# A change to a kernel

A Trainium2 kernel in Tile for eight cores. Each change is traced through the code before it is run; then its result is given, and at the end why.

## The inputs

From the reference program:

~~~python
kernel_name = 'mk_decoder_postln_d1_seqx_r4_14c534'
~~~

The reference program's inputs, by name, type and shape, before any split over the cores:

~~~text
x: bfloat16 [4, 512, 256]
ctx_1024: bfloat16 [4, 512, 256]
L0_attn_Wq: bfloat16 [256, 128]
L0_attn_Wk: bfloat16 [256, 128]
L0_attn_Wg1: bfloat16 [256, 16]
L0_attn_Wg2: bfloat16 [16, 128]
L0_attn_Wv: bfloat16 [256, 256]
L0_attn_Wg: bfloat16 [256, 256]
L0_attn_bg: bfloat16 [256]
L0_attn_Wo: bfloat16 [256, 256]
L0_xattn_W_q: bfloat16 [256, 256]
L0_xattn_W_k: bfloat16 [256, 256]
L0_xattn_W_v: bfloat16 [256, 256]
L0_xattn_W_o: bfloat16 [256, 256]
L0_xattn_b_o: bfloat16 [256]
L0_ffn_W_r: bfloat16 [256, 256]
L0_ffn_W_k: bfloat16 [256, 256]
L0_ffn_W_v: bfloat16 [256, 256]
L0_ffn_mu_r: bfloat16 [256]
L0_ffn_mu_k: bfloat16 [256]
~~~

## The kernel

This version passes the check below. Parts that the changes do not touch are left out, as marked.

~~~python
import numpy as np
import concourse.bass as bass
import concourse.tile as tile
from concourse import mybir
from concourse.libnrt import PhysicalAddress, get_dma_mask_from_physical, logical_to_physical_core_id
BF = mybir.dt.bfloat16
F32 = mybir.dt.float32
ACTF = mybir.ActivationFunctionType
ALU = mybir.AluOpType
AX = mybir.AxisListType
GROUPS = [list(range(8))]
def input_shard_spec():
    b = (("core_a", "core_b"), None, None)
    return {"x": b, "ctx_1024": b}
def _consts():
    p = np.arange(128)
    ident = np.eye(128)
    ones = np.ones((128, 128))
    ones128 = np.full((128, 128), 1.0 / 128.0)
    later = (p[:, None] > p[None, :]).astype(np.float64)
    ind = (p[:, None] // 8 == np.arange(16)[None, :]).astype(np.float64)
    bd = (p[:, None] // 8 == np.arange(256)[None, :] // 16).astype(np.float64)
    return np.concatenate([ident, ones, ones128, later, ind, bd], axis=1)
def _np_bf16(a):
    import ml_dtypes
    return np.ascontiguousarray(a).astype(ml_dtypes.bfloat16)
def kernel(tc: tile.TileContext, ins: dict, outs: list) -> None:
    nc = tc.nc
    out = outs[0]
    cst_d = nc.inline_tensor(_np_bf16(_consts()), name="cst_tab")
    qm = (np.arange(128)[:, None] // 16 == np.arange(8)[None, :]).astype(np.float64)
    qmask_d = nc.inline_tensor(_np_bf16(np.repeat(qm[:, :, None], 128, axis=2)), name="qmask_tab")
    core = np.zeros((8, 128, 1))
    core[1::2] = 1.0
    core_d = nc.inline_tensor(core.astype(np.float32), name="core_tab")
    from contextlib import ExitStack
    V, A, G = nc.vector, nc.scalar, nc.gpsimd
    mm = nc.tensor.matmul
    with ExitStack() as es:
        sb = es.enter_context(tc.sbuf_pool(name="sb", bufs=1))
        ps2 = es.enter_context(tc.psum_pool(name="ps2", bufs=2))
        ps = es.enter_context(tc.psum_pool(name="ps", bufs=3))
        psa = es.enter_context(tc.psum_pool(name="psa", bufs=1))
        def S(shape, dt, name):
            return sb.tile(shape, dt, name=name)
        def P2(shape, name, dt=F32):
            return ps2.tile(shape, dt, name=name, tag="big")
        def P1(shape, name, dt=F32):
            return ps.tile(shape, dt, name=name, tag="one")
        def PA(shape, name, dt=F32):
            return psa.tile(shape, dt, name=name, tag="av")
        es.enter_context(tc.manual_schedule())
        todo = []
        def at(t, fn, *a):
            todo.append((t, len(todo), fn, a))
        epsc = S([128, 1], F32, "epsc")
        eps8 = S([128, 1], F32, "eps8")
        c40 = S([128, 1], F32, "c40")
        zero = S([128, 128], BF, "zero")
# ... lines 60 to 66 stand in the diff
        V.memset(eps8[:], 8e-5)
        V.memset(c40[:], 40.0)
        V.memset(zero[:], 0.0)
        V.memset(recv[:], 0.0)
        x_d, c_d = ins["x"], ins["ctx_1024"]
        cst = S([128, 784], BF, "cst")
        xo = S([128, 2, 256], BF, "xo")
        xp = S([128, 2, 256], BF, "xp")
        ctx = S([128, 4, 256], BF, "ctx")
        flag = S([128, 1], F32, "flag")
        def wload(eng, name, cols, key):
            t = S([128, 2, cols], BF, name)
            eng.dma_start(out=t[:], in_=ins[key][:, :].rearrange("(n p) c -> p n c", p=128))
            return t
        def bload(eng, name, key):
            t = S([128, 256], BF, name)
            eng.dma_start(out=t[:], in_=ins[key][None, :].to_broadcast((128, 256)))
            return t
        wv = wload(nc.scalar, "wv", 256, "L0_attn_Wv")
        nc.scalar.dma_start(out=cst[:, 0:128], in_=cst_d[:, 0:128])
        nc.scalar.dma_start(out=wg1[:, :, 0:16], in_=ins["L0_attn_Wg1"][:, :].rearrange("(n p) c -> p n c", p=128))
        nc.scalar.dma_start(out=wg2[0:16, :], in_=ins["L0_attn_Wg2"][:, :])
        nc.scalar.preload_act_table_set("natural_log_exp_and_others")
        pid = nc.sync.partition_id()
        half = pid % 2
        nc.sync.dma_start(out=xo[:], in_=x_d[0, bass.ds(half * 256, 256), :].rearrange("(n p) c -> p n c", p=128))
        nc.sync.dma_start(out=xp[:], in_=x_d[0, 0:256, :].rearrange("(n p) c -> p n c", p=128))
        wk = wload(nc.sync, "wk", 128, "L0_attn_Wk")
        wq = wload(nc.sync, "wq", 128, "L0_attn_Wq")
        nc.sync.dma_start(out=flag[:], in_=core_d[bass.ds(pid, 1), :, :].rearrange("a p c -> p (a c)"))
        wg = wload(nc.sync, "wg", 256, "L0_attn_Wg")
        bg = bload(nc.sync, "bg", "L0_attn_bg")
        nc.sync.dma_start(out=ctx[:], in_=c_d[0].rearrange("(n p) c -> p n c", p=128))
        xwk = wload(nc.sync, "xwk", 256, "L0_xattn_W_k")
        xwv = wload(nc.sync, "xwv", 256, "L0_xattn_W_v")
        wo = wload(nc.sync, "wo", 256, "L0_attn_Wo")
        xwq = wload(nc.sync, "xwq", 256, "L0_xattn_W_q")
        bo = bload(nc.sync, "bo", "L0_xattn_b_o")
        xwo = wload(nc.sync, "xwo", 256, "L0_xattn_W_o")
        fwr = wload(nc.sync, "fwr", 256, "L0_ffn_W_r")
# ... lines 107 to 109 left out
        qmask = S([128, 8, 128], BF, "qmask")
        nc.gpsimd.dma_start(out=cst[:, 128:784], in_=cst_d[:, 128:784])
        with nc.allow_non_contiguous_dma(reason="256 two-byte values each"):
            nc.gpsimd.dma_start(out=mu[:, 0, :], in_=ins["L0_ffn_mu_r"].rearrange("(n p) -> p n", p=128))
            nc.gpsimd.dma_start(out=mu[:, 1, :], in_=ins["L0_ffn_mu_k"].rearrange("(n p) -> p n", p=128))
        nc.gpsimd.dma_start(out=qmask[:], in_=qmask_d[:, :, :])
        ident = cst[:, 0:128]
        ones = cst[:, 128:256]
# ... lines 118 to 120 left out
        bdm = cst[:, 528:784]
        va = S([128, 4, 16, 17], BF, "va")
        G.memset(va[:, :, :, 16:17], 1.0)
        def transpose(dst, src):
            nc.tensor.transpose(dst, src, ident)
        psum = {}
        def tsl(T):
            return slice(T * 128, (T + 1) * 128)
        def transposes(src, j, name):
            pt = psum[name] = P1([128, 2, 256], name, BF)
            for i in range(2):
                for c in range(2):
                    transpose(pt[:, c, i * 128 : (i + 1) * 128], src[:, j + i, c * 128 : (c + 1) * 128])
        wvc = S([128, 2, 256], BF, "wvc")
        wvm = S([128, 32], F32, "wvm")
        wvr = S([128, 2, 16, 16, 8], BF, "wvr")
        def head_means():
            V.tensor_reduce(wvm[:], wv[:].rearrange("p c (h v) -> p (c h) v", v=16), AX.X, ALU.add)
            V.tensor_scalar(wvm[:], wvm[:], 1.0 / 16.0, None, ALU.mult)
        def centre(c):
            V.tensor_tensor(
                wvc[:, c, :].rearrange("p (h v) -> p h v", v=16),
                wv[:, c, :].rearrange("p (h v) -> p h v", v=16),
                wvm[:, 16 * c : 16 * c + 16].unsqueeze(2).to_broadcast((128, 16, 16)),
                ALU.subtract,
            )
        def replicate(eng, c, b):
            eng.tensor_copy(
                out=wvr[:, c, 8 * b : 8 * b + 8],
                in_=wvc[:, c, :].rearrange("p (h v) -> p v h", v=16)[:, 8 * b : 8 * b + 8, :].unsqueeze(3).to_broadcast((128, 8, 16, 8)),
            )
        wg1T = S([128, 256], BF, "wg1T")
        wgg = S([128, 2, 128], BF, "wgg")
        def g1t():
            p = psum["g1"] = P1([128, 256], "g1p", BF)
            for c in range(2):
                transpose(p[:, c * 128 : (c + 1) * 128], wg1[:, c, :])
        def g12():
            p = psum["g12"] = P1([128, 2, 128], "ggp")
            for c in range(2):
                mm(p[:, c, :], lhsT=wg1T[:, c * 128 : (c + 1) * 128], rhs=wg2[:], start=True, stop=True)
        xoT = S([128, 2, 256], BF, "xoT")
        xpT = S([128, 2, 256], BF, "xpT")
        qkT = S([128, 2, 256], BF, "qkT")
        ga = S([128, 2, 128], F32, "ga")
# ... lines 166 to 182 stand in the diff
            G.memset(gz[:, :, 0:1], 0.0)
            G.tensor_copy(out=gz[:, :, 1:128], in_=g[:, 1, 1:128].unsqueeze(1).to_broadcast((128, 8, 127)))
        vrs = S([128, 2, 2, 8, 128], BF, "vrs")
        u = S([128, 2, 2, 8, 128], BF, "u")
        st = S([128, 2, 2, 8, 128], BF, "st")
        w = S([128, 2, 2, 8, 128], BF, "w")
        def values(name, T, b, j0=0, n=8):
            vr = psum[name] = P2([128, n, 128], name)
            for j in range(n):
                for c in range(2):
                    mm(vr[:, j, :], lhsT=wvr[:, c, 8 * b + j0 + j].rearrange("p h k -> p (h k)"), rhs=xoT[:, c, tsl(T)], start=c == 0, stop=c == 1)
        def vcopy(name, T, b):
            A.copy(out=vrs[:, T, b], in_=psum[name][:])
        def umul(eng, T, b, j0=0, n=8, name=None):
            src = psum[name][:] if name else vrs[:, T, b, j0 : j0 + n]
            eng.tensor_tensor(u[:, T, b, j0 : j0 + n], src, qkT[:, 0, tsl(T)].unsqueeze(1).to_broadcast((128, n, 128)), ALU.mult)
        def wmul(eng, T, b, j0=0, n=8):
            eng.tensor_tensor(w[:, T, b, j0 : j0 + n], st[:, T, b, j0 : j0 + n], qkT[:, 1, tsl(T)].unsqueeze(1).to_broadcast((128, n, 128)), ALU.mult)
        def scan(T, b, j, n=1):
            V.tensor_tensor_scan(
                st[:, T, b, j : j + n, :].rearrange("p j f -> p (j f)"),
                g[:, T, :] if n == 1 else gz[:, 0:n, :].rearrange("p j f -> p (j f)"),
                u[:, T, b, j : j + n, :].rearrange("p j f -> p (j f)"),
                0.0,
                ALU.mult,
                ALU.add,
            )
        def scans(T, b, j0, j1):
            for j in range(j0, j1):
                scan(T, b, j)
        at(2.6, head_means)
        at(3.5, centre, 0)
        at(3.5, g1t)
        at(3.9, lambda: V.tensor_copy(out=wg1T[:], in_=psum["g1"][:]))
        at(4.0, replicate, G, 0, 0)
        at(4.1, centre, 1)
        at(4.3, g12)
        at(4.45, replicate, V, 1, 0)
        at(4.5, transposes, xo, 0, "xoTp")
        at(5.0, lambda: V.tensor_copy(out=wgg[:], in_=psum["g12"][:]))
        at(5.0, replicate, G, 0, 1)
# ... lines 224 to 255 stand in the diff
        vt = S([128, 3, 256], BF, "vt")
        er = S([128, 3, 128], F32, "er")
        kt = S([128, 3, 128], BF, "kt")
        dec = S([128, 2, 128], F32, "dec")
        qd = S([128, 3, 128], BF, "qd")
        bds = S([128, 2, 256], BF, "bds")
        def tokens(name, w_, pool):
            p = psum[name] = pool([128, 3, 128], name)
            for i, (a, n) in enumerate(tm):
                for c in range(2):
                    mm(p[:, i, :], lhsT=(xoT, xpT)[a][:, c, tsl(n)], rhs=w_[:, c, :], start=c == 0, stop=c == 1)
        def tvalues(i):
            a, n = tm[i]
            p = psum["vp%d" % i] = P1([128, 256], "vp")
            for c in range(2):
                mm(p[:], lhsT=(xoT, xpT)[a][:, c, tsl(n)], rhs=wvc[:, c, :], start=c == 0, stop=c == 1)
        def tvcopy(i):
            p = psum["vp%d" % i]
            if tm[i][0]:
                A.activation(vt[:, i, :], p[:], ACTF.Copy, scale=flag[:])
            else:
                A.copy(out=vt[:, i, :], in_=p[:])
        def tgates_a():
            A.activation(gt[:], psum["kt"][:], ACTF.Abs)
            A.activation(gt[:], gt[:], ACTF.Exp, scale=-1.0)
            A.activation(gt[:], gt[:], ACTF.Ln, bias=1.0)
        def tgates_b():
            V.scalar_tensor_tensor(ltok[:], psum["kt"][:], 0.0, gt[:], ALU.min, ALU.subtract)
        def suffix():
            rp = psum["rp"] = P1([128, 3, 128], "rp")
            mm(rp[:, 0, :], lhsT=later, rhs=ltok[:, 0, :], start=True, stop=False)
            mm(rp[:, 0, :], lhsT=ones, rhs=ltok[:, 1, :], start=False, stop=True)
            mm(rp[:, 1, :], lhsT=later, rhs=ltok[:, 1, :], start=True, stop=True)
            mm(rp[:, 2, :], lhsT=later, rhs=ltok[:, 2, :], start=True, stop=True)
        def states():
            stp = psum["st"] = P1([128, 2, 256], "stp")
            mm(stp[:, 0, :], lhsT=kt[:, 0, :], rhs=vt[:, 0, :], start=True, stop=False)
            mm(stp[:, 0, :], lhsT=kt[:, 1, :], rhs=vt[:, 1, :], start=False, stop=True)
            mm(stp[:, 1, :], lhsT=kt[:, 2, :], rhs=vt[:, 2, :], start=True, stop=True)
        def decay(T):
            V.tensor_tensor_scan(dec[:, T, :], g[:, T, :], zero[:], 1.0, ALU.mult, ALU.add)
# ... lines 297 to 328 stand in the diff
        def gate_mm(T):
            zp = psum["z"] = P1([128, 256], "zp")
            for c in range(2):
                mm(zp[:], lhsT=xoT[:, c, tsl(T)], rhs=wg[:, c, :], start=c == 0, stop=False)
            mm(zp[:], lhsT=ones128, rhs=bg[:], start=False, stop=True)
        def gate_a(T):
            A.activation(zc[:, T, :], psum["z"][:], ACTF.Relu, bias=c40[:])
            A.activation(ez[:, T, :], zc[:, T, :], ACTF.Exp, scale=-1.0, bias=c40[:])
        def gate_b(T):
            A.activation(ez[:, T, :], ez[:, T, :], ACTF.Ln, bias=1.0)
# ... lines 339 to 352 stand in the diff
        qbds = S([128, 2, 2, 8, 128], BF, "qbds")
        mvs, rss = {}, {}
        def ln_stats(yp, name):
            st6 = S([128, 6], F32, name + "6")
            mvs[name] = S([128, 2], F32, name + "mv")
            V.bn_stats(out=st6[:], in_=yp)
            V.bn_aggr(out=mvs[name][:], in_=st6[:])
        def ln_rs(name):
            rs = rss[name] = S([128, 1], F32, name + "rs")
            A.activation(rs[:], mvs[name][:, 1:2], ACTF.Ln, bias=epsc[:])
            A.activation(rs[:], rs[:], ACTF.Exp, scale=-0.5)
        def ln_out(yp, name, dst):
            V.tensor_scalar(dst, yp, mvs[name][:, 0:1], rss[name][:], ALU.subtract, ALU.mult)
        def transpose_tile(src, name):
            pt = psum[name] = P1([128, 2, 128], name, BF)
            for c in range(2):
                transpose(pt[:, c, :], src[:, c * 128 : (c + 1) * 128])
        sqs = S([128, 2, 256], F32, "sqs")
        ss = S([128, 2, 16], F32, "ss")
        ogs = S([128, 2, 256], F32, "ogs")
        ogn = S([128, 2, 256], BF, "ogn")
        ogT = S([128, 2, 2, 128], BF, "ogT")
        x1T = S([128, 2, 2, 128], BF, "x1T")
        qs = S([128, 2, 2, 128], BF, "qs")
        def o_mm(T):
            op = psum["o%d" % T] = P1([128, 256], "op")
            opv = op[:].rearrange("p (h v) -> p h v", v=16)
            mm(op[:], lhsT=qd[:, T, :], rhs=bds[:, T, :], start=True, stop=False, skip_group_check=True)
            if T == 1:
                mm(op[:], lhsT=qd[:, 2, :], rhs=bds[:, 0, :], start=False, stop=False, skip_group_check=True)
            for b in range(2):
                for j in range(8):
                    mm(opv[:, :, 8 * b + j], lhsT=w[:, T, b, j, :], rhs=ind, start=False, stop=True, skip_group_check=True)
        def o_sq(T):
            op = psum["o%d" % T]
            A.activation(sqs[:, T, :], op[:], ACTF.Square)
        def o_sum(T):
            V.tensor_reduce(ss[:, T, :], sqs[:, T, :].rearrange("p (h v) -> p h v", v=16), AX.X, ALU.add)
            V.tensor_tensor(ogs[:, T, :], psum["o%d" % T][:], gate[:, T, :], ALU.mult)
        def o_rs(T):
            A.activation(ss[:, T, :], ss[:, T, :], ACTF.Ln, scale=1.0 / 16.0, bias=eps8[:])
            A.activation(ss[:, T, :], ss[:, T, :], ACTF.Exp, scale=-0.5)
        def o_norm(T):
            V.tensor_tensor(
                ogn[:, T, :].rearrange("p (h v) -> p h v", v=16),
                ogs[:, T, :].rearrange("p (h v) -> p h v", v=16),
                ss[:, T, :].unsqueeze(2).to_broadcast((128, 16, 16)),
                ALU.mult,
            )
        def y1_mm(T):
            yp = psum["y1%d" % T] = P1([128, 256], "y1")
            mm(yp[:], lhsT=ident, rhs=xo[:, T, :], start=True, stop=False)
            for c in range(2):
                mm(yp[:], lhsT=ogT[:, T, c, :], rhs=wo[:, c, :], start=False, stop=c == 1)
        def q_mm(T):
            qp = psum["q%d" % T] = P1([128, 2, 128], "qp")
            for d in range(2):
                for c in range(2):
                    mm(qp[:, d, :], lhsT=xwq[:, c, d * 128 : (d + 1) * 128], rhs=x1T[:, T, c, :], start=c == 0, stop=c == 1)
        def q_bd(T, d):
            V.tensor_tensor(qbds[:, T, d], qmask[:], qs[:, T, d, :].unsqueeze(1).to_broadcast((128, 8, 128)), ALU.mult)
        def evac(copy, dst, name):
            copy(out=dst, in_=psum[name][:])
        def tail(T, copy, times):
            n = "t%d" % T
            steps = [
                (o_mm, T),
                (o_sq, T),
                (o_sum, T),
                (o_rs, T),
                (o_norm, T),
                (transpose_tile, ogn[:, T, :], n + "og"),
                (evac, copy, ogT[:, T], n + "og"),
                (y1_mm, T),
                (lambda: ln_stats(psum["y1%d" % T][:], n + "l1"),),
                (ln_rs, n + "l1"),
                (lambda: ln_out(psum["y1%d" % T][:], n + "l1", x1s[:, T, :]),),
                (transpose_tile, x1s[:, T, :], n + "x1"),
                (evac, copy, x1T[:, T], n + "x1"),
                (q_mm, T),
                (evac, copy, qs[:, T], "q%d" % T),
                (q_bd, T, 0),
                (q_bd, T, 1),
            ]
# ... lines 437 to 451 stand in the diff
            p = psum["kc"] = P1([128, 512], "kcp")
            for c in range(2):
                mm(p[:], lhsT=xwk[:, c, d * 128 : (d + 1) * 128], rhs=ctxT[:, c, :], start=c == 0, stop=c == 1)
        def vc_mm(k):
            p = psum["vc%d" % k] = P1([128, 256], "vcp")
            for c in range(2):
                mm(p[:], lhsT=ctxT[:, c, k * 128 : (k + 1) * 128], rhs=xwv[:, c, :], start=c == 0, stop=c == 1)
# ... lines 459 to 473 stand in the diff
        wvT = S([128, 2, 256], BF, "wvT")
        fT = S([128, 2, 2, 256], BF, "fT")
        def mu_prep():
            G.tensor_copy(out=muf[:], in_=mu[:])
            G.tensor_scalar(omu[:], muf[:], -1.0, 1.0, ALU.mult, ALU.add)
        def f_tr(i, wf):
            pt = psum["f%d" % i] = P1([128, 2, 256], "fwt", BF)
            for d in range(2):
                for c in range(2):
                    transpose(pt[:, c, d * 128 : (d + 1) * 128], wf[:, d, c * 128 : (c + 1) * 128])
        def f_scale(i):
# ... lines 485 to 493 stand in the diff
                at(t + 0.7, f_scale, i)
        units = [(T, d, k) for T in (1, 0) for d in range(2) for k in range(4)]
        pts = {}
        def scores(n):
            T, d, k = units[n]
            scp = psum["s%d" % n] = P2([128, 8, 128], "scp")
            for hh in range(2):
                mm(scp[:, 4 * hh : 4 * hh + 4, :], lhsT=kcT[:, d, k * 128 : (k + 1) * 128], rhs=qbds[:, T, d, 4 * hh : 4 * hh + 4, :], start=True, stop=True)
        def expo(n):
            pts[n] = sb.tile([128, 8, 128], BF, name="pt", tag="pt", bufs=4)
            A.activation(pts[n][:], psum["s%d" % n][:], ACTF.Exp, scale=0.25)
        def av(n):
            T, d, k = units[n]
            if d + k == 0:
# ... lines 508 to 520 stand in the diff
        def a_norm(T):
            avp = psum["av%d" % T]
            V.reciprocal(rc[:, T, :], avp[:, :, 16])
            V.tensor_tensor(at_[:, T, :].rearrange("p (h v) -> p h v", v=16), avp[:, :, 0:16], rc[:, T, :].unsqueeze(2).to_broadcast((128, 16, 16)), ALU.mult)
        def y2_a(T):
            y2 = psum["y2%d" % T] = P1([128, 256], "y2")
            mm(y2[:], lhsT=ident, rhs=x1s[:, T, :], start=True, stop=False)
            mm(y2[:], lhsT=ones128, rhs=bo[:], start=False, stop=False)
        def y2_b(T):
            for c in range(2):
                mm(psum["y2%d" % T][:], lhsT=atT[:, T, c, :], rhs=xwo[:, c, :], start=False, stop=c == 1)
        def finish(T, times):
            n = "t%d" % T
            steps = [
                (a_norm, T),
                (transpose_tile, at_[:, T, :], n + "at"),
                (evac, V.tensor_copy, atT[:, T], n + "at"),
                (y2_a, T),
                (y2_b, T),
                (lambda: ln_stats(psum["y2%d" % T][:], n + "l2"),),
                (ln_rs, n + "l2"),
                (lambda: ln_out(psum["y2%d" % T][:], n + "l2", x2[:, T, :]),),
                (transpose_tile, x2[:, T, :], n + "x2"),
                (evac, V.tensor_copy, x2T[:, :, 1 + T * 128 : 129 + T * 128], n + "x2"),
            ]
# ... lines 546 to 555 stand in the diff
        y3 = S([128, 2, 256], F32, "y3")
# ... lines 557 to 585 stand in the diff
            V.tensor_tensor(y3[:, T, :], psum["fo%d" % T][:], er_[:, T, :], ALU.mult)
# ... lines 587 to 624 stand in the diff
        def send(arm, to, dst, src, sem):
            me = phys(arm, arm.logical % 8)
            pa = PhysicalAddress.from_phys(phys(arm, to), node_id=arm.node_id_4)
            cc.remote_dma(dst, src, remote_sem=sem, pid=pa.pnc, routing_id=pa.rid, dma_engine_mask=get_dma_mask_from_physical(me, phys(arm, to)))
        def incs(arm, senders, to):
            return sum(get_dma_mask_from_physical(phys(arm, r), phys(arm, to)).bit_count() for r in senders)
        ov = out[:, :, :].rearrange("b (h t p) c -> t p (b h) c", h=2, p=128)
        def exchange_last():
            G.tensor_copy(out=lastc[:], in_=x2T[:, :, 256])
            for arm in tc.SwitchCoreId([mybir.EngineType.Pool]):
                r = arm.logical % 8
                if r % 2 == 0:
                    send(arm, r + 1, recv[:], lastc[:], cc.sems[0])
                else:
                    cc.wait_inc(cc.sems[0], incs(arm, [r - 1], r), acquire=[recv[:]])
        def gather(T):
# ... lines 641 to 654 stand in the diff
~~~

## The check

Each version is built for the chip and then run in the instruction-level simulator with its race detector on. The run must end, and the outputs must be finite and agree with the reference within bounds. A version can fail by a data race, a semaphore race, a deadlock, NaN or inf, wrong values, a read of memory that it has not written, or a refusal by the build. The simulator fills memory that was never written with NaN and refuses most reads of bytes that still belong to an earlier tile. Tile gives a tile its slot at its first write; tiles of one tag take their slots in the order in which the code first writes them, while other ready work may be reordered; a deadlock over slots is found when the kernel is built.

## Change 1, to the kernel above

~~~diff
--- before.py
+++ after.py
@@ -60,7 +60,7 @@
         wg1 = S([128, 2, 128], BF, "wg1")
         wg2 = S([128, 128], BF, "wg2")
         recv = S([128, 2], BF, "recv")
-        every = S([128, 2, 8, 256], BF, "every")
+        every = [S([128, 8, 256], BF, f"every{T}") for T in range(2)]
         V.memset(wg1[:], 0.0)
         V.memset(wg2[:], 0.0)
         V.memset(epsc[:], 1e-5)
@@ -166,17 +166,19 @@
         lown = S([128, 2, 128], F32, "lown")
         g = S([128, 2, 128], F32, "g")
         gz = S([128, 8, 128], F32, "gz")
-        def lanes(name, w_):
-            p = psum[name] = P1([128, 256], name)
-            for c in range(2):
-                mm(p[:], lhsT=w_[:, c, :], rhs=xoT[:, c, :], start=c == 0, stop=c == 1)
+        def lanes(name, w_, T):
+            p = psum[name, T] = P1([128, 128], name)
+            for c in range(2):
+                mm(p[:], lhsT=w_[:, c, :], rhs=xoT[:, c, tsl(T)], start=c == 0, stop=c == 1)
+        def lcopy(name, i, T):
+            A.copy(out=qkT[:, i, tsl(T)], in_=psum[name, T][:])
         def gates_a(T):
-            A.activation(ga[:, T, :], psum["kg"][:, tsl(T)], ACTF.Abs)
+            A.activation(ga[:, T, :], psum["kg", T][:], ACTF.Abs)
             A.activation(ga[:, T, :], ga[:, T, :], ACTF.Exp, scale=-1.0)
         def gates_b(T):
             A.activation(ga[:, T, :], ga[:, T, :], ACTF.Ln, bias=1.0)
         def gates_c(T):
-            V.scalar_tensor_tensor(lown[:, T, :], psum["kg"][:, tsl(T)], 0.0, ga[:, T, :], ALU.min, ALU.subtract)
+            V.scalar_tensor_tensor(lown[:, T, :], psum["kg", T][:], 0.0, ga[:, T, :], ALU.min, ALU.subtract)
         def gates_d(T):
             A.activation(g[:, T, :], lown[:, T, :], ACTF.Exp, scale=1.0 / 16.0)
         def gates_rep():
@@ -224,32 +226,32 @@
         at(5.1, transposes, xp, 0, "xpTp")
         at(5.15, lambda: A.copy(out=xoT[:, :, 128:256], in_=psum["xoTp"][:, :, 128:256]))
         at(5.4, lambda: V.tensor_copy(out=xoT[:, :, 0:128], in_=psum["xoTp"][:, :, 0:128]))
-        at(5.5, lambda: A.copy(out=xpT[:], in_=psum["xpTp"][:]))
-        at(5.6, replicate, V, 1, 1)
-        at(5.7, lanes, "kg", wgg)
-        at(6.1, lanes, "k", wk)
-        at(6.3, gates_a, 1)
-        at(6.6, values, "vr10a", 1, 0, 0, 4)
-        at(6.9, lambda: A.copy(out=qkT[:, 0, :], in_=psum["k"][:]))
-        at(7.1, gates_b, 1)
-        at(7.4, gates_c, 1)
-        at(7.6, umul, V, 1, 0, 0, 4, "vr10a")
-        at(7.7, gates_d, 1)
-        at(8.1, values, "vr10b", 1, 0, 4, 4)
-        at(8.2, gates_rep)
-        at(8.3, scans, 1, 0, 0, 4)
-        at(9.7, umul, V, 1, 0, 4, 4, "vr10b")
-        at(10.6, scans, 1, 0, 4, 8)
-        at(9.0, values, "vr11", 1, 1)
-        at(10.4, vcopy, "vr11", 1, 1)
-        at(11.0, lanes, "q", wq)
-        at(11.6, lambda: A.copy(out=qkT[:, 1, :], in_=psum["q"][:]))
-        at(11.4, umul, G, 1, 1, 4, 4)
-        at(12.0, umul, V, 1, 1, 0, 4)
-        at(12.6, wmul, G, 1, 0)
-        at(13.0, scan, 1, 1, 0, 4)
-        at(14.5, scan, 1, 1, 4, 4)
-        at(16.2, wmul, V, 1, 1)
+        at(5.45, lambda: V.tensor_copy(out=xpT[:], in_=psum["xpTp"][:]))
+        at(5.6, lanes, "kg", wgg, 1)
+        at(5.7, lanes, "k", wk, 1)
+        at(5.8, replicate, V, 1, 1)
+        at(5.85, values, "vr10a", 1, 0, 0, 4)
+        at(5.9, gates_a, 1)
+        at(6.4, lcopy, "k", 0, 1)
+        at(6.5, gates_b, 1)
+        at(6.9, gates_c, 1)
+        at(7.0, umul, V, 1, 0, 0, 4, "vr10a")
+        at(7.1, gates_d, 1)
+        at(7.3, values, "vr10b", 1, 0, 4, 4)
+        at(7.5, gates_rep)
+        at(7.8, scans, 1, 0, 0, 4)
+        at(8.9, umul, V, 1, 0, 4, 4, "vr10b")
+        at(9.7, scans, 1, 0, 4, 8)
+        at(8.2, values, "vr11", 1, 1)
+        at(9.1, vcopy, "vr11", 1, 1)
+        at(10.0, lanes, "q", wq, 1)
+        at(10.6, lcopy, "q", 1, 1)
+        at(10.4, umul, G, 1, 1, 4, 4)
+        at(11.1, umul, V, 1, 1, 0, 4)
+        at(11.6, wmul, G, 1, 0)
+        at(12.0, scan, 1, 1, 0, 4)
+        at(14.0, scan, 1, 1, 4, 4)
+        at(15.5, wmul, V, 1, 1)
         tm = [(1, 0), (1, 1), (0, 0)]
         gt = S([128, 3, 128], F32, "gt")
         ltok = S([128, 3, 128], BF, "ltok")
@@ -297,32 +299,37 @@
         def qdecay():
             G.tensor_tensor(qd[:, 0:2, :], dec[:], qkT[:, 1, :].rearrange("p (t f) -> p t f", t=2), ALU.mult)
             G.tensor_scalar(qd[:, 2, :], qd[:, 1, :], dec[:, 0, 127:128], None, ALU.mult)
-        at(7.5, tokens, "kt", wgg, P1)
-        at(8.2, tgates_a)
-        at(9.65, tgates_b)
-        at(10.3, suffix)
-        at(10.8, tokens, "kp", wk, PA)
-        at(11.1, lambda: A.activation(er[:], psum["rp"][:], ACTF.Exp, scale=1.0 / 16.0))
+        at(6.9, tokens, "kt", wgg, P1)
+        at(7.6, tgates_a)
+        at(8.85, tgates_b)
+        at(9.2, suffix)
+        at(9.6, tokens, "kp", wk, PA)
+        at(10.2, lambda: A.activation(er[:], psum["rp"][:], ACTF.Exp, scale=1.0 / 16.0))
         for i in range(3):
-            at(11.3 + i * 0.3, tvalues, i)
-            at(11.9 + i * 0.4, tvcopy, i)
-        at(12.5, lambda: V.tensor_tensor(kt[:], psum["kp"][:], er[:], ALU.mult))
-        at(13.3, states)
-        at(14.3, lambda: V.tensor_tensor(bds[:], psum["st"][:], bdm.unsqueeze(1).to_broadcast((128, 2, 256)), ALU.mult))
-        at(12.9, gates_a, 0)
-        at(13.3, gates_b, 0)
-        at(13.7, gates_c, 0)
-        at(13.8, gates_d, 0)
-        at(14.2, decay, 1)
-        at(14.4, decay, 0)
-        at(14.7, qdecay)
-        at(13.0, values, "vr00", 0, 0)
-        at(14.1, vcopy, "vr00", 0, 0)
-        at(14.0, values, "vr01", 0, 1)
-        at(15.0, vcopy, "vr01", 0, 1)
-        at(15.8, umul, G, 0, 0, 0, 4)
-        at(16.9, umul, G, 0, 0, 4, 4)
-        at(18.0, umul, G, 0, 1)
+            at(10.3 + i * 0.3, tvalues, i)
+            at(10.8 + i * 0.4, tvcopy, i)
+        at(11.3, lambda: V.tensor_tensor(kt[:], psum["kp"][:], er[:], ALU.mult))
+        at(12.2, states)
+        at(13.2, lambda: V.tensor_tensor(bds[:], psum["st"][:], bdm.unsqueeze(1).to_broadcast((128, 2, 256)), ALU.mult))
+        at(11.3, lanes, "kg", wgg, 0)
+        at(11.4, lanes, "k", wk, 0)
+        at(11.5, lanes, "q", wq, 0)
+        at(11.9, gates_a, 0)
+        at(12.3, gates_b, 0)
+        at(12.35, lcopy, "k", 0, 0)
+        at(12.36, lcopy, "q", 1, 0)
+        at(12.7, gates_c, 0)
+        at(12.8, gates_d, 0)
+        at(13.2, decay, 1)
+        at(13.4, decay, 0)
+        at(13.7, qdecay)
+        at(12.3, values, "vr00", 0, 0)
+        at(14.3, vcopy, "vr00", 0, 0)
+        at(13.5, values, "vr01", 0, 1)
+        at(15.2, vcopy, "vr01", 0, 1)
+        at(15.2, umul, G, 0, 0, 0, 4)
+        at(16.3, umul, G, 0, 0, 4, 4)
+        at(17.4, umul, G, 0, 1)
         ez = S([128, 2, 256], F32, "ez")
         zc = S([128, 2, 256], F32, "zc")
         gate = S([128, 2, 256], F32, "gate")
@@ -339,14 +346,14 @@
             A.activation(ez[:, T, :], ez[:, T, :], ACTF.Exp, scale=-1.0)
         def gate_out(T):
             V.scalar_tensor_tensor(gate[:, T, :], zc[:, T, :], 40.0, ez[:, T, :], ALU.subtract, ALU.mult)
-        at(15.0, gate_mm, 1)
-        at(15.9, gate_a, 1)
-        at(16.8, gate_b, 1)
-        at(17.6, gate_out, 1)
-        at(19.7, gate_mm, 0)
-        at(20.2, gate_a, 0)
-        at(21.0, gate_b, 0)
-        at(24.3, gate_out, 0)
+        at(12.2, gate_mm, 1)
+        at(12.9, gate_a, 1)
+        at(13.7, gate_b, 1)
+        at(15.45, gate_out, 1)
+        at(18.9, gate_mm, 0)
+        at(21.0, gate_a, 0)
+        at(23.0, gate_b, 0)
+        at(24.5, gate_out, 0)
         x2 = S([128, 2, 256], BF, "x2")
         x2T = S([128, 2, 260], BF, "x2T")
         x1s = S([128, 2, 256], BF, "x1s")
@@ -437,15 +444,15 @@
             assert len(steps) == len(times)
             for t, (fn, *a) in zip(times, steps):
                 at(t, fn, *a)
-        tail(1, A.copy, [17.0, 17.6, 18.0, 18.5, 18.95, 19.5, 19.8, 20.2, 20.8, 21.5, 22.0, 22.6, 23.0, 23.4, 24.0, 24.4, 25.0])
-        at(16.95, scans, 0, 0, 0, 3)
-        at(19.3, scans, 0, 0, 3, 7)
-        at(21.25, scan, 0, 0, 7)
-        at(21.3, scan, 0, 1, 0)
-        at(21.35, wmul, G, 0, 0)
-        at(22.5, scans, 0, 1, 1, 7)
-        at(25.6, scan, 0, 1, 7)
-        at(25.9, wmul, V, 0, 1)
+        tail(1, A.copy, [16.1, 16.7, 17.1, 17.6, 18.0, 18.5, 18.8, 19.1, 19.8, 20.4, 20.9, 21.5, 21.9, 22.2, 22.8, 23.1, 23.7])
+        at(16.0, scans, 0, 0, 0, 3)
+        at(18.3, scans, 0, 0, 3, 7)
+        at(20.2, scan, 0, 0, 7)
+        at(20.25, scan, 0, 1, 0)
+        at(20.25, wmul, G, 0, 0)
+        at(21.3, scans, 0, 1, 1, 6)
+        at(24.3, scans, 0, 1, 6, 8)
+        at(24.4, wmul, V, 0, 1)
         ctxT = S([128, 2, 512], BF, "ctxT")
         kcT = S([128, 2, 512], BF, "kcT")
         def kc_mm(d):
@@ -459,15 +466,14 @@
         def vc_copy(k):
             A.copy(out=va[:, k, :, 0:16], in_=psum["vc%d" % k][:].rearrange("p (h v) -> p h v", v=16))
         for i, j in enumerate((0, 2)):
-            at(17.55 + i * 0.4, transposes, ctx, j, "ctxTp%d" % i)
-            at(17.9 + i * 0.9, lambda j=j, i=i: A.copy(out=ctxT[:, :, j * 128 : (j + 2) * 128], in_=psum["ctxTp%d" % i][:]))
+            at(14.6 + i * 0.1, transposes, ctx, j, "ctxTp%d" % i)
+            at(15.9 + i * 0.1, lambda j=j, i=i: A.copy(out=ctxT[:, :, j * 128 : (j + 2) * 128], in_=psum["ctxTp%d" % i][:]))
         for d in range(2):
-            at(20.7 + d * 1.1, kc_mm, d)
-            at(21.8 + d * 0.3, lambda d=d: A.copy(out=kcT[:, d, :], in_=psum["kc"][:]))
+            at((16.5, 17.5)[d], kc_mm, d)
+            at((17.2, 18.2)[d], lambda d=d: A.copy(out=kcT[:, d, :], in_=psum["kc"][:]))
         for k in range(4):
-            t = (22.7, 23.2, 24.3, 24.9)[k]
-            at(t, vc_mm, k)
-            at(t + 0.5, vc_copy, k)
+            at((17.9, 18.55, 19.4, 20.3)[k], vc_mm, k)
+            at((18.3, 19.2, 19.9, 20.5)[k], vc_copy, k)
         muf = S([128, 2, 2], F32, "muf")
         omu = S([128, 2, 2], F32, "omu")
         wmix = S([128, 2, 2, 2, 256], BF, "wmix")
@@ -485,9 +491,9 @@
             for c in range(2):
                 G.tensor_scalar(wmix[:, i, 0, c, :], fT[:, i, c, :], muf[:, i, c : c + 1], None, ALU.mult)
                 G.tensor_scalar(wmix[:, i, 1, c, :], fT[:, i, c, :], omu[:, i, c : c + 1], None, ALU.mult)
-        at(25.0, mu_prep)
+        at(24.0, mu_prep)
         for i, wf in ((0, fwr), (1, fwk), (2, fwv)):
-            t = (29.0, 31.0, 32.9)[i]
+            t = (28.0, 29.5, 31.0)[i]
             at(t, f_tr, i, wf)
             at(t + 0.3, evac, V.tensor_copy, fT[:, i] if i < 2 else wvT[:], "f%d" % i)
             if i < 2:
@@ -508,13 +514,97 @@
                 psum["av%d" % T] = PA([128, 16, 17], "av")
             for h in range(8):
                 mm(psum["av%d" % T][:, 8 * d + h, :], lhsT=pts[n][:, h, :], rhs=va[:, k, 8 * d + h, :], start=d + k + h == 0, stop=k == 3, skip_group_check=True)
-        E1, E0 = 26.1, 36.5
+        E1, E0 = 25.0, 34.5
         for n in range(16):
             t = E1 + 0.95 * n if n < 8 else E0 + 0.95 * (n - 8)
             at(t, expo, n)
             at(t - 0.9, scores, n)
             at(t + 0.95, av, n)
-        tail(0, V.tensor_copy, [26.6, 27.3, 27.6, 28.9, 29.2, 29.7, 30.0, 30.1, 30.8, 31.8, 32.2, 32.7, 33.0, 33.2, 33.8, 34.2, 34.9])
+        tail(0, V.tensor_copy, [25.7, 26.3, 26.6, 27.2, 27.6, 28.1, 28.4, 28.7, 29.3, 29.8, 30.3, 30.9, 31.2, 31.4, 32.0, 32.4, 33.0])
+        mbd = S([128, 2, 8, 16], BF, "mbd")
+        pq = S([128, 2, 512], BF, "pq")
+        nmax = S([128, 1], BF, "nmax")
+        safe_f = S([1, 1], F32, "safe_f")
+        safe = S([1, 1], mybir.dt.int32, "safe")
+        reg = {}
+        def m_mm():
+            p = psum["m"] = P1([128, 2, 8, 16], "mq")
+            for d in range(2):
+                for c in range(2):
+                    blk = xwq[:, c, d * 128 : (d + 1) * 128]
+                    mm(p[:, d].rearrange("p h v -> p (h v)"), lhsT=blk, rhs=blk, start=c == 0, stop=c == 1)
+        def m_mask():
+            V.tensor_tensor(mbd[:], psum["m"][:], qmask[:, :, 0:16].unsqueeze(1).to_broadcast((128, 2, 8, 16)), ALU.mult)
+        def kn_mm(d):
+            p = psum["kn"] = P1([128, 512], "kn")
+            mm(p[:], lhsT=mbd[:, d].rearrange("p h v -> p (h v)"), rhs=kcT[:, d, :], start=True, stop=True)
+        def kn_mul(d):
+            V.tensor_tensor(pq[:, d, :], psum["kn"][:], kcT[:, d, :], ALU.mult)
+        def kn_sum():
+            p = psum["n2"] = P1([128, 4, 2, 8], "n2")
+            for k in range(4):
+                for d in range(2):
+                    mm(p[:, k, d, :], lhsT=pq[:, d, k * 128 : (k + 1) * 128], rhs=qmask[:, :, 0], start=True, stop=True)
+        def kn_max():
+            V.tensor_reduce(nmax[:], psum["n2"][:].rearrange("p k d h -> p (k d h)"), AX.X, ALU.max)
+        def kn_t():
+            p = psum["nt"] = P1([1, 128], "nt")
+            mm(p[:], lhsT=nmax[:], rhs=ident, start=True, stop=True)
+        def kn_cmp():
+            V.tensor_reduce(safe_f[:], psum["nt"][:], AX.X, ALU.max)
+            V.tensor_scalar(safe[:], safe_f[:], 324.0, None, ALU.is_le)
+        ENG = (mybir.EngineType.PE, mybir.EngineType.Activation, mybir.EngineType.DVE)
+        def kn_load():
+            reg["safe"] = nc.values_load(safe[0:1, 0:1], engines=ENG, min_val=0, max_val=1, skip_runtime_bounds_check_because="a comparison's result")
+        at(26.4, m_mm)
+        at(27.25, m_mask)
+        at(27.4, kn_mm, 0)
+        at(28.2, kn_mul, 0)
+        at(28.9, kn_mm, 1)
+        at(29.8, kn_mul, 1)
+        at(30.5, kn_sum)
+        at(30.7, kn_max)
+        at(31.3, kn_t)
+        at(31.6, kn_cmp)
+        at(32.5, kn_load)
+        negm = S([128, 128], BF, "negm")
+        negmT = S([128, 128], BF, "negmT")
+        mrow = S([128, 16], F32, "mrow")
+        mbk = S([128, 2, 8, 128], BF, "mbk")
+        def exact(T):
+            for d in range(2):
+                for h in range(8):
+                    p = P1([128, 512], "qk")
+                    mm(p[:], lhsT=qbds[:, T, d, h, :], rhs=kcT[:, d, :], start=True, stop=True)
+                    V.tensor_reduce(mrow[:, 8 * d + h : 8 * d + h + 1], p[:], AX.X, ALU.max)
+            V.memset(negm[:], 0.0)
+            V.tensor_scalar(negm[:, 0:16], mrow[:], -1.0, None, ALU.mult)
+            p = P1([128, 128], "nm", BF)
+            transpose(p[:], negm[:])
+            V.tensor_copy(out=negmT[:], in_=p[:])
+            for d in range(2):
+                V.tensor_tensor(
+                    mbk[:, d],
+                    negmT[:].unsqueeze(1).to_broadcast((128, 8, 128)),
+                    ident[:, 8 * d : 8 * d + 8].unsqueeze(2).to_broadcast((128, 8, 128)),
+                    ALU.mult,
+                )
+            for d in range(2):
+                for k in range(4):
+                    for hh in range(2):
+                        p = P1([128, 4, 128], "sx")
+                        mm(p[:], lhsT=kcT[:, d, k * 128 : (k + 1) * 128], rhs=qbds[:, T, d, 4 * hh : 4 * hh + 4, :], start=True, stop=False)
+                        mm(p[:], lhsT=ones, rhs=mbk[:, d, 4 * hh : 4 * hh + 4, :], start=False, stop=True)
+                        pt = sb.tile([128, 4, 128], BF, name="px", tag="px", bufs=2)
+                        A.activation(pt[:], p[:], ACTF.Exp, scale=0.25)
+                        for h in range(4):
+                            hd = 8 * d + 4 * hh + h
+                            mm(psum["av%d" % T][:, hd, :], lhsT=pt[:, h, :], rhs=va[:, k, hd, :], start=d + k + hh + h == 0, stop=k == 3, skip_group_check=True)
+        def guard(T):
+            with tc.If(reg["safe"] == 0, preferred_fallthrough_block=False):
+                exact(T)
+        at(E0 - 0.3, guard, 1)
+        at(E0 + 0.95 * 8 + 0.25, guard, 0)
         at_ = S([128, 2, 256], BF, "at")
         atT = S([128, 2, 2, 128], BF, "atT")
         rc = S([128, 2, 16], F32, "rc")
@@ -546,10 +636,10 @@
             assert len(steps) == len(times)
             for t, (fn, *a) in zip(times, steps):
                 at(t, fn, *a)
-        finish(1, [35.0, 36.8, 37.1, 37.2, 37.6, 38.2, 38.9, 39.4, 40.0, 40.3])
+        finish(1, [34.3, 35.0, 35.3, 35.4, 36.0, 36.5, 37.2, 37.7, 38.2, 38.5])
         E = E0 + 0.95 * 8
         finish(0, [E + 0.5, E + 1.2, E + 1.5, E - 0.4, E + 1.7, E + 2.3, E + 3.0, E + 3.4, E + 4.0, E + 4.3])
-        x3 = S([128, 2, 256], BF, "x3")
+        x3 = [S([128, 256], BF, f"x3{T}") for T in range(2)]
         er_ = S([128, 2, 256], F32, "er_")
         kr = S([128, 2, 2, 128], BF, "kr")
         ka = S([128, 2, 2, 128], BF, "ka")
@@ -557,29 +647,30 @@
         def cols(T, i, lo=0, hi=128):
             return slice(1 - i + T * 128 + lo, 1 - i + T * 128 + hi)
         def f_tiles(T, pool):
-            psum["fr%d" % T] = pool([128, 512], "frk")
+            psum["r%d" % T] = pool([128, 256], "fr")
+            psum["k%d" % T] = pool([128, 2, 128], "fk")
         def r_mm(T, i, start):
-            p = psum["fr%d" % T]
-            for c in range(2):
-                mm(p[:, 0:256], lhsT=x2T[:, c, cols(T, i)], rhs=wmix[:, 0, i, c, :], start=start and c == 0, stop=i == 1, skip_group_check=True)
+            p = psum["r%d" % T]
+            for c in range(2):
+                mm(p[:], lhsT=x2T[:, c, cols(T, i)], rhs=wmix[:, 0, i, c, :], start=start and c == 0, stop=i == 1, skip_group_check=True)
         def k_mm(T, i, lo, hi, start=False):
-            p = psum["fr%d" % T][:, 256:512].rearrange("p (d f) -> p d f", d=2)
+            p = psum["k%d" % T]
             for d in range(2):
                 for c in range(2):
                     mm(p[:, d, lo:hi], lhsT=wmix[:, 1, i, c, d * 128 : (d + 1) * 128], rhs=x2T[:, c, cols(T, i, lo, hi)], start=start and d + c == 0, stop=i == 1, skip_group_check=True)
         def f_relu(T):
-            A.activation(kr[:, T].rearrange("p d f -> p (d f)"), psum["fr%d" % T][:, 256:512], ACTF.Relu)
+            A.activation(kr[:, T], psum["k%d" % T][:], ACTF.Relu)
         def f_square(T):
             V.tensor_tensor(ka[:, T], kr[:, T], kr[:, T], ALU.mult)
         def sig_a(T):
-            A.activation(er_[:, T, :], psum["fr%d" % T][:, 0:256], ACTF.Exp, scale=-1.0)
+            A.activation(er_[:, T, :], psum["r%d" % T][:], ACTF.Exp, scale=-1.0)
         def sig_b(T):
             V.tensor_scalar(er_[:, T, :], er_[:, T, :], 1e18, 1.0, ALU.min, ALU.add)
         def sig_c(T):
             A.activation(er_[:, T, :], er_[:, T, :], ACTF.Ln)
             A.activation(er_[:, T, :], er_[:, T, :], ACTF.Exp, scale=-1.0)
         def o3_mm(T):
-            fp = psum["fo%d" % T] = P1([128, 256], "fo")
+            fp = psum["fo%d" % T] = (PA if T else P1)([128, 256], "fo")
             for d in range(2):
                 mm(fp[:], lhsT=ka[:, T, d, :], rhs=wvT[:, d, :], start=d == 0, stop=d == 1)
         def y3_a(T):
@@ -587,38 +678,38 @@
             V.tensor_tensor(y3[:, T, :], y3[:, T, :], x2[:, T, :], ALU.add)
             ln_stats(y3[:, T, :], "t%dl3" % T)
         def y3_b(T):
-            ln_out(y3[:, T, :], "t%dl3" % T, x3[:, T, :])
-        at(42.0, f_tiles, 1, P1)
-        at(42.0, r_mm, 1, 0, True)
-        at(42.5, k_mm, 1, 0, 0, 128)
-        at(43.0, k_mm, 1, 1, 1, 128)
+            ln_out(y3[:, T, :], "t%dl3" % T, x3[T][:])
+        at(39.0, f_tiles, 1, P1)
+        at(39.0, r_mm, 1, 0, True)
+        at(39.5, k_mm, 1, 0, 0, 128, True)
+        at(40.0, k_mm, 1, 1, 1, 128)
         F = E + 4.6
         at(F - 0.5, lambda: V.tensor_copy(out=x2T[:, :, 0], in_=recv[:]))
-        at(F, f_tiles, 0, P2)
-        at(F, r_mm, 0, 0, True)
-        at(F + 0.2, r_mm, 0, 1, False)
-        at(F + 0.4, k_mm, 0, 0, 0, 128)
+        at(F, k_mm, 1, 1, 0, 1)
+        at(F + 0.1, r_mm, 1, 1, False)
+        at(F + 0.2, f_tiles, 0, P2)
+        at(F + 0.3, r_mm, 0, 0, True)
+        at(F + 0.4, r_mm, 0, 1, False)
+        at(F + 0.5, k_mm, 0, 0, 0, 128, True)
         at(F + 0.6, k_mm, 0, 1, 0, 128)
-        at(F + 0.8, k_mm, 1, 1, 0, 1)
-        at(F + 0.9, r_mm, 1, 1, False)
-        at(F + 0.95, sig_a, 0)
-        at(F + 1.3, sig_b, 0)
-        at(F + 1.8, f_relu, 0)
-        at(F + 1.9, f_relu, 1)
-        at(F + 2.0, sig_c, 0)
-        at(F + 2.0, f_square, 0)
-        at(F + 2.2, f_square, 1)
-        at(F + 2.3, o3_mm, 0)
-        at(F + 2.5, o3_mm, 1)
-        at(F + 2.6, sig_a, 1)
-        at(F + 2.7, sig_b, 1)
-        at(F + 2.8, sig_c, 1)
-        at(F + 3.1, y3_a, 0)
-        at(F + 4.0, y3_a, 1)
+        at(F + 0.4, f_relu, 1)
+        at(F + 0.5, f_square, 1)
+        at(F + 0.7, sig_a, 1)
+        at(F + 0.8, sig_b, 1)
+        at(F + 0.9, sig_a, 0)
+        at(F + 0.95, sig_b, 0)
+        at(F + 1.0, sig_c, 1)
+        at(F + 1.3, o3_mm, 1)
+        at(F + 2.0, f_relu, 0)
+        at(F + 2.2, f_square, 0)
+        at(F + 2.3, sig_c, 0)
+        at(F + 2.4, y3_a, 1)
+        at(F + 2.5, o3_mm, 0)
+        at(F + 3.0, ln_rs, "t1l3")
+        at(F + 3.1, y3_b, 1)
+        at(F + 3.2, y3_a, 0)
         at(F + 4.2, ln_rs, "t0l3")
         at(F + 4.5, y3_b, 0)
-        at(F + 5.2, ln_rs, "t1l3")
-        at(F + 5.5, y3_b, 1)
         lastc = S([128, 2], BF, "lastc")
         def phys(arm, r):
             return logical_to_physical_core_id(arm.logical - arm.logical % 8 + r, arm.node_id_4)
@@ -641,14 +732,14 @@
             for arm in tc.SwitchCoreId([mybir.EngineType.Pool, mybir.EngineType.SP]):
                 r = arm.logical % 8
                 if r:
-                    send(arm, 0, every[:, T, r, :], x3[:, T, :], cc.sems[1 + T])
+                    send(arm, 0, every[T][:, r, :], x3[T][:], cc.sems[1 + T])
                 else:
-                    nc.sync.dma_start(out=ov[T, :, 0, :], in_=x3[:, T, :])
-                    cc.wait_inc(cc.sems[1 + T], incs(arm, range(1, 8), 0), acquire=[every[:, T]])
-                    nc.sync.dma_start(out=ov[T, :, 1:8, :], in_=every[:, T, 1:8, :])
-        at(41.0, exchange_last)
-        at(F + 6.0, gather, 0)
-        at(F + 6.1, gather, 1)
-        cc = es.enter_context(tc.collective(replica_groups=GROUPS, shared_outs=[recv[:], every[:]], sems=3))
+                    nc.sync.dma_start(out=ov[T, :, 0, :], in_=x3[T][:])
+                    cc.wait_inc(cc.sems[1 + T], incs(arm, range(1, 8), 0), acquire=[every[T][:]])
+                    nc.sync.dma_start(out=ov[T, :, 1:8, :], in_=every[T][:, 1:8, :])
+        at(38.7, exchange_last)
+        at(F + 4.6, gather, 1)
+        at(F + 6.1, gather, 0)
+        cc = es.enter_context(tc.collective(replica_groups=GROUPS, shared_outs=[recv[:], every[0][:], every[1][:]], sems=3))
         for t, i, fn, a in sorted(todo, key=lambda e: e[:2]):
             fn(*a)
~~~

### Trace

1. The diff, in order.
- `every` becomes two tiles [128, 8, 256].
- `lanes` is split by T: P1 tiles [128, 128] under `psum[name, T]`. `lcopy` fills halves of `qkT`, and the gates read the new keys.
- Times move for the projections, scans, tokens, states, gates, context work and `tail`.
- A guard block is new: `m_mm`, `kn_*`, `values_load`, `exact(T)` under `tc.If`. Its PSUM tiles are P1 ("one").
- `finish` times move, and `x3` is split by T.
- `f_tiles` now makes two tiles per T, "fr" and "fk". T=1 takes them from P1, T=0 from P2. `o3_mm(1)` uses PA.
- The final stage, `exchange_last` and `gather` are retimed; `gather` uses the split tiles.

2. PSUM budget. `ps2` has bufs=2 of [128, 8, 128] fp32, which is 4 KiB each, so 4 banks. `ps` has bufs=3 with one bank each, so 3. `psa` has 1. That is all 8 banks per partition that the Trainium skill's PSUM page gives. Tag "one" therefore has exactly three slots, and the new P1 tiles compete for them.

3. `lanes`, T=1. "kg" is at 5.6, "k" at 5.7, and "kt" tokens at 6.9. Earlier holders: g12 is evacuated at 5.0, xoTp at 5.15 and 5.4, xpTp at 5.45. `gates_c` ends kg at 6.9 and `lcopy` ends k at 6.4. At most three are live, and each release rests on ACT or DVE work that needs no later P1 tile. This closes.

4. `lanes`, T=0. Times 11.3, 11.4 and 11.5 put kg, k and q in all three slots once vp0, vp1 and vp2 are copied (10.8, 11.2, 11.6). Do `states` and `gate_mm`, both at 12.2, then starve? The readers are `gates_a` 11.9, `gates_b` 12.3, `lcopy` 12.35 and 12.36 on ACT, and `gates_c` 12.7 on DVE. `gate_a`, the first ACT step needing `gate_mm`, is at 12.9, and DVE's need of `st` is at 13.2. So the k and q slots come free without `states`. This closes.

5. `qkT` by halves. `umul(V, 1, ...)` reads `tsl(1)` of index 0, written by `lcopy("k", 0, 1)` at 6.4 before 7.0. `wmul` T=1 at 11.6 follows the q copy at 10.6. T=0 halves are copied at 12.35 and 12.36; `qdecay` at 13.7 and `umul` T=0 at 15.2 come later. Every byte has a writer first.

6. Norm check tiles, 26.4 to 32.5. "op" T=0 is held 25.7 to 26.6, "mq" 26.4 to 27.25, "kn" 27.4 to 28.2, t0og 28.1 to 28.4, y1 28.7 to 30.3, "kn" again 28.9 to 29.8, "fwt" 29.5 to 29.8, "n2" 30.5 to 30.7. Three live at most, at 29.5 (y1, kn, fwt). `kn_t` at 31.3 joins t0x1 and f2, whose copies at 31.2 and 31.3 do not need it. This closes.

7. `guard(1)` at E0 - 0.3 = 34.2. The last earlier P1 holder is q0, copied at 32.0. `finish(1)` starts its y2 at 35.4. `exact(1)` has three free slots, and each "qk", "nm" and "sx" tile is consumed inside the block.

8. The late P1 tiles. `at(39.0, f_tiles, 1, P1)` creates `psum["r1"]` and `psum["k1"]`, both tag "one". `at(39.0, r_mm, 1, 0, True)` first writes r1, and `at(39.5, k_mm, 1, 0, 0, 128, True)` first writes k1. Two of three slots are taken. The old code held one tile "frk" here.

Their last reads: r1 by `sig_a` at F + 0.7, k1 by `f_relu` at F + 0.4. E = 34.5 + 7.6 = 42.1 and F = 46.7, so these stand at 47.4 and 47.1. In addition `k_mm(1, 1, 0, 1)` at 46.7 and `r_mm(1, 1, False)` at 46.8 still have to write them. Both tiles span 39 to 47.

9. Which tiles of the same tag are first written in that span? `finish(0)` and `guard(0)` give them, with E = 42.1:
- `y2_a(0)` at E - 0.4 = 41.7: `P1([128, 256], "y2")` takes the third slot.
- `guard(0)` at E + 0.25 = 42.35: `exact(0)` first writes "qk", a P1 tile.
- `transpose_tile(at_[:, 0, :])` at E + 1.2 = 43.3: a P1 tile.
- `transpose_tile(x2[:, 0, :])` at E + 4.0 = 46.1: a P1 tile.

The order r1, k1, y20, then "qk" makes a fourth live tile in three slots.

10. Could one of the three be released first? y20 is read by `ln_out` at E + 3.4, after `y2_b(0)` at E + 1.7, which reads `atT[:, 0]`. That is the evacuation of the transpose at 43.3, itself a P1 tile queued behind. So y20 waits on a tile that needs a slot.

r1 and k1 wait on the F matmuls. Those read `x2T[:, :, 0]`, copied from `recv`, whose data depends only on T=1's last column, so there is no data cycle through T=0. Could the scheduler pull them ahead? They are issued on PE after `guard(0)`; `tc.If` is scheduled as a discrete unit, and its first P1 write already lacks a slot. `es.enter_context(tc.manual_schedule())` with the sorted `todo` fixes the emitted order too. Without the guard, the PE transpose at 43.3 would stand in the same place before the F matmuls.

11. Does a different pool relieve it? `P1` is printed with `tag="one"` and `bufs=3`; names "fr", "fk", "y2" and "qk" do not alter the tag. P2 is used only for T=0. In the old version, frk plus y20 left one slot for the transposes, which accounts for its passing. Nothing printed gives a fourth.

12. Remaining places. `x3[T]` and `every[T]` keep writers and readers matched, with `shared_outs` and `acquire` naming each tile. `o3_mm(1)` on PA follows `a_norm(0)`, the last reader of av0. Starting r1 and k1 in separate banks, each with its own `start`, keeps their zero regions apart. The SBUF total cannot be formed from the printed lines.

13. Weighing. Slot exhaustion on tag "one" holds on every schedule that keeps the written order: r1, k1 and y20 fill the slots, and the next P1 tile precedes all three releases. It is a cycle over slots, found when the kernel is built, before any value or race matters. The forecast is a deadlock.

Verdict before the run: it deadlocks (chance of passing: 5 in 100).

### Result

The version deadlocked.

~~~text
concourse.bass_interp.DeadlockException: Deadlock detected!
Tile qk_1641 (needed by I-1640, BassTileConditionalBlock from kernel.py::604) is waiting for a slot of tag 'one' of pool 'ps' (bufs=3); all of that tag's slots are held by fk_1582, fr_1581, y2_1629.
If the tiles on a line above must be live at the same time, raise bufs= for their tag or give some of them another tag.
Core 0, ins I-1840, InstReciprocal from kernel.py::613 deadlocked waiting for instruction I-1756, InstMatmult from kernel.py::602 to complete in instruction I-1840
Core 0, ins I-1840, InstReciprocal from kernel.py::613 deadlocked waiting for instruction I-1838, InstMatmult from kernel.py::602 to complete in instruction I-1840
Core 0, ins I-1840, InstReciprocal from kernel.py::613 deadlocked waiting 
~~~

## Trying a fix

Steps 8 to 10 found this fault: fr_1581 and fk_1582 are r1 and k1, y2_1629 is y20, and qk_1641 is first written in guard(0). Opening y20 after the at_ evacuation leaves one slot to recycle and keeps the split of r1 and k1.

~~~diff
--- before.py
+++ after.py
@@ -639,5 +639,5 @@
         finish(1, [34.3, 35.0, 35.3, 35.4, 36.0, 36.5, 37.2, 37.7, 38.2, 38.5])
         E = E0 + 0.95 * 8
-        finish(0, [E + 0.5, E + 1.2, E + 1.5, E - 0.4, E + 1.7, E + 2.3, E + 3.0, E + 3.4, E + 4.0, E + 4.3])
+        finish(0, [E + 0.5, E + 1.2, E + 1.5, E + 1.6, E + 1.7, E + 2.3, E + 3.0, E + 3.4, E + 4.0, E + 4.3])
         x3 = [S([128, 256], BF, f"x3{T}") for T in range(2)]
         er_ = S([128, 2, 256], F32, "er_")
~~~

With r1 and k1 held, the third slot serves each qk, nm and sx tile in turn, then the at_ transpose, y20 and the x2 transpose. Every one has its last read before the next first write, and fo0 comes after r1 and k1 are released. The risk is that the conditional block needs more than one slot at once, or that a race or value fault was hidden behind the deadlock. Neither shows in the printed code, so a pass is likely. Chance of passing: 82 in 100.

The patched version deadlocked.

~~~text
concourse.bass_interp.DeadlockException: Deadlock detected!
Tile qk_1638 (needed by I-1637, BassTileConditionalBlock from kernel.py::604) is waiting for a slot of tag 'one' of pool 'ps' (bufs=3); only 2 of that tag's slots are held (by fk_1582, fr_1581), but this control-flow block can't start until as many are free as its body uses.
If the tiles on a line above must be live at the same time, raise bufs= for their tag or give some of them another tag.
Core 0, ins I-1837, InstReciprocal from kernel.py::613 deadlocked waiting for instruction I-1753, InstMatmult from kernel.py::602 to complete in instruction I-1837
Core 0, ins I-1837, InstReciprocal from kernel.py::613 deadlocked waiting for instruction I-1835, InstMatmult from kernel.py::602 to complete in instruction I-1837
Core 0, ins I-1837, InstReciprocal from kernel.py::613 deadlocked waiting 
~~~

### A second try, on top of the first

The first try's cause was incomplete and its patch fell short: y2_1629 is gone, but fk_1582 and fr_1581 still stop qk_1638. The message, cut at its end, says that the block of kernel.py::604 needs as many free slots as its body uses. exact(0) first writes 16 qk, one nm and 16 sx tiles, all tag 'one', so it likely claims all bufs=3. Change 1 set this off by adding guard(0) at 42.35 between the first writes of r1 and k1 at 39.0 and 39.5 and their last reads at 47.4 and 47.1. A repair must leave no tag 'one' tile live across guard(0). guard(1) at 34.2 meets that already. Merging r1 and k1 would still hold one slot, so their first matmuls move behind guard(0), and the first patch stays.

~~~diff
--- before.py
+++ after.py
@@ -680,8 +680,8 @@
         def y3_b(T):
             ln_out(y3[:, T, :], "t%dl3" % T, x3[T][:])
-        at(39.0, f_tiles, 1, P1)
-        at(39.0, r_mm, 1, 0, True)
-        at(39.5, k_mm, 1, 0, 0, 128, True)
-        at(40.0, k_mm, 1, 1, 1, 128)
+        at(E + 0.3, f_tiles, 1, P1)
+        at(E + 0.3, r_mm, 1, 0, True)
+        at(E + 0.35, k_mm, 1, 0, 0, 128, True)
+        at(E + 0.4, k_mm, 1, 1, 1, 128)
         F = E + 4.6
         at(F - 0.5, lambda: V.tensor_copy(out=x2T[:, :, 0], in_=recv[:]))
~~~

At 42.35 the T=1 tiles of tag 'one' are evacuated and nothing new has been opened, so guard(0) finds three free slots. After it r1 and k1 take two, and the at_ transpose, y20 and the x2 transpose share the third in turn. All matmuls that read x2T for T=1 keep their written inputs. The remaining risk is a race, an instruction limit or a value fault in the new guard that both deadlocks hid. Chance of passing: 84 in 100.

The patched version passed the check.

The run confirms that clearing tag 'one' across guard(0) removes the deadlock; the patched version was not run on a chip. It cures the fault, and gives up issuing y2_a(0) and T=1's first matmuls ahead of the guard. "A repair must leave no tag 'one' tile live across guard(0)" is too strong: exact(0) could draw from P2, idle after expo at 41.15. The second hunk alone was not run.

## Why change 1 failed

Two rules decide it. By the stated check, tiles of one tag are first written in code order, so work behind `guard(0)` cannot take a slot first. Holding two of three slots is therefore already enough to stop it.

The holders cannot be freed in front of the block. y20 needs the attention output and its transpose. fr and fk await `r_mm(1, 1, False)` and `k_mm(1, 1, 0, 1)`; `cols(1, 1)` starts at column 128 of `x2T`, which T=0's final evacuation writes.

Before the change there was no block. One "frk" tile and y20 left a slot that the two transposes of `finish(0)` used in turn. `guard(1)` passes because no tile of the tag is live at 34.2 by the printed times.

On a chip. The build stops while the instructions are being ordered, so no program exists and nothing reaches a chip.

The trace in hindsight. Step 9 decided the forecast: the three holders and "qk" that it names are those of the first message. Its count of "a fourth live tile in three slots" is true but not the whole demand, since the block also could not start with one slot free. Step 7's three free slots satisfy the block rule.

Step 10 is false in two places: "there is no data cycle through T=0", and the F matmuls "read `x2T[:, :, 0]`". For T=1, i=1 the slice is columns 128 to 255, and `k_mm(1, 1, 0, 1)` reads column 128, which T=0's evacuation writes (columns 1 to 128). The release of r1 and k1 therefore depends on T=0's data, and the cycle over slots runs through it. Column 0 feeds `r_mm(0, 1, False)` and `k_mm(0, 1, 0, 128)`. Column 128 also settles the question of pulling work ahead: the last matmuls into r1 and k1 cannot run before that evacuation, which is behind the guard.

Step 6 omits `f_tr` of i=0, at 28.0 to 28.3, so "Three live at most, at 29.5" is also reached at 28.1 (kn, fwt, t0og); the maximum stands. Step 4 lists `gates_b` among the readers of the three PSUM tiles; it reads `ga` only, which leaves the conclusion as it is. Step 11's "P2 is used only for T=0" holds of the `f_tiles` calls alone: `values` and `scores` draw from P2 for T=1 as well.

To carry over. When one long-lived PSUM tile is split in two under the same tag, or a new block draws on that tag, list the live holders at each later first write and check whether any holder's release depends on work behind that write. For a control-flow block, count the slots that the tiles first written in its body use as needed free at its start, even where its tiles are consumed one after another.
